# A change to a kernel

A Trainium2 kernel in raw Bass. Each change is traced through the code before it is run; then its result is given, and at the end why.

## The inputs

From the reference program:

~~~python
kernel_name = 'mk_gps_d2_gnn_r8_4cd360'
~~~

The reference program's inputs, by name, type and shape:

~~~text
x: float32 [1250, 512]
src: int32 [41250]
dst: int32 [41250]
L0_gnn_W_self: float32 [512, 512]
L0_gnn_W_neigh: float32 [512, 512]
L0_gnn_bias: float32 [512]
L0_gnn_gamma: float32 [512]
L0_gnn_beta: float32 [512]
L0_mix_Wq: float32 [512, 512]
L0_mix_bq: float32 [512]
L0_mix_Wk: float32 [512, 512]
L0_mix_bk: float32 [512]
L0_mix_Wv: float32 [512, 512]
L0_mix_bv: float32 [512]
L0_ffn_w_gate: float32 [1408, 512]
L0_ffn_w_up: float32 [1408, 512]
L0_ffn_w_down: float32 [512, 1408]
L1_gnn_W_l: float32 [512, 512]
L1_gnn_b_l: float32 [512]
L1_gnn_W_r: float32 [512, 512]
L1_gnn_gamma: float32 [512]
L1_gnn_beta: float32 [512]
L1_mix_w_qkv: float32 [512, 1536]
L1_mix_proj_mat: float32 [8, 64, 64]
L1_mix_w_proj: float32 [512, 512]
L1_mix_b_proj: float32 [512]
L1_ffn_w_gating: float32 [512, 16]
L1_ffn_w1: float32 [16, 512, 256]
L1_ffn_w2: float32 [16, 256, 512]
~~~

## The kernel

This version passes the check below. Parts that the changes do not touch are left out, as marked.

~~~python
from contextlib import ExitStack, contextmanager
import concourse.bass as bass
from concourse import mybir
F32, F16, I32 = mybir.dt.float32, mybir.dt.float16, mybir.dt.int32
ALU, ACT, AX = mybir.AluOpType, mybir.ActivationFunctionType, mybir.AxisListType
ds = bass.ds
N, D, E = 1250, 512, 41250
TP, NT = 125, 10
KT = D // 128
CHUNKS = [(0, 418), (418, 416), (834, 416)]
H, DH = 8, 64
FFN, FT = 1408, 11
NE, HID, CAP = 16, 256, 312
CT = CAP // 3
SLOTS = NE * CAP
A_SCALE, W_SCALE = 16.0, 64.0
UNSCALE = 1.0 / (A_SCALE * W_SCALE)
EPS = 1e-5
PASSES = [(0, 0), (0, 1), (1, 0)]
EC, ER = 128, E // 128
NCH = 384
SEG = 12
RING = 6
SHARE = 4
BASE = 4096.0
HS = N // 2
HW = 314
ONE_COL = 626
Q_BANKS = [(2, 3), (0, 1)]
PER_SEG = 1 + SEG - SEG // SHARE
EXACT = 2048
class Own:
    def __init__(self, eng, sem):
        self.eng, self.sem, self.base, self.k = eng, sem, 0, 0
    def mark(self, ins):
        ins.then_inc(self.sem, 1)
        self.k += 1
        return self.base + self.k
    def after(self, mark):
        self.eng.wait_ge(self.sem, mark)
    def step(self, ins):
        self.after(self.mark(ins))
    @contextmanager
    def loop(self, count, marks):
        base = self.base + self.k
        with self.eng.Fori(0, count) as i:
            self.base, self.k = i * marks + base, 0
            yield i
            assert self.k == marks, (self.k, marks)
        self.base, self.k = base + count * marks, 0
class Banks:
    def __init__(self, full, free):
        self.full, self.free, self.before, self.uses, self.count = full, free, {}, {}, [0] * 8
    def stage(self, name, uses):
        self.before[name], self.uses[name] = list(self.count), uses
        for b, n in uses.items():
            self.count[b] += n
    def acquire(self, eng, stage, b, k):
        eng.wait_ge(self.free[b], k + (self.before[stage][b] + 1))
    def filled(self, eng, stage, b, k):
        eng.wait_ge(self.full[b], k + (self.before[stage][b] + 1))
    def emptied(self, eng, stage, b, k):
        eng.wait_ge(self.free[b], k + (self.before[stage][b] + 2))
    def after_products(self, eng, stage):
        for b, n in self.uses[stage].items():
            eng.wait_ge(self.full[b], self.before[stage][b] + n)
    def after_evacuation(self, eng, stage):
        for b, n in self.uses[stage].items():
            eng.wait_ge(self.free[b], self.before[stage][b] + n + 1)
def gps_two_layers(nc, t, out):
    ctx = ExitStack()
    with ctx:
# ... lines 73 to 75 left out
        def region(name, size):
            nonlocal top
            start[name] = top
            top += size + (-size) % 32
            assert top <= nc.sbuf_usable_end, (name, top)
        def at(name, shape, dt, where, offset=0):
            return nc.alloc_sbuf_tensor_at(name, shape, dt, offset=start[where] + offset)
# ... lines 83 to 85 left out
        X = at("X", [TP, NT, D], F32, "X")
        XN = at("XN", [TP, NT, D], F32, "XN")
        XK = at("XK", [TP, 2, NT, D], F16, "XK")
        XT = at("XT", [128, 2, KT, N], F16, "XT")
        MT = at("MT", [128, 2, KT, N], F16, "MT")
        AT = at("AT", [TP, 2, NT, N], F16, "AT")
        W = [at(f"W{s}", [128, 2, 2048], F16, "W", 8192 * s) for s in range(3)]
        STG = [at(f"STG{s}", [128, 2048], F32, "STG", 8192 * s) for s in range(2)]
        def rows(s):
            return W[s][:, :, :].rearrange("p a (k o) -> p a k o", k=KT)
        BC = at("BC", [TP, 6, D], F32, "BC")
        BQ, BV, BIAS, GAMMA, BETA, BPROJ = (BC[:, n, :] for n in range(6))
        QT = at("QT", [128, KT, N], F32, "XN")
        EK = at("EK", [TP, NT, D], F32, "AT")
        V = at("V", [TP, NT, KT, 130], F32, "AT", 20480)
        QW = at("QW", [TP, 2, 2, D], F32, "AT", 20480)
        CTX = at("CTX", [128, KT, 128], F32, "AT", 41280)
        KTOP = at("KTOP", [TP, D], F32, "AT", 43328)
        KDIAG = at("KDIAG", [128, KT, 128], F32, "AT", 45376)
        IDX = at("IDX", [128, 2, 3, EC], I32, "MT", 17408)
        IDXF = at("IDXF", [128, 2, 3, EC], F32, "MT")
        SRC, SRCV, DST, SRCB = (at(n, [128, NCH], F32, "MT", 5024 + 1536 * k) for k, n in enumerate(("SRC", "SRCV", "DST", "SRCB")))
        DREL = at("DREL", [128, 2, NCH], F16, "MT", 11168)
        I2 = at("I2", [TP, 2, 2, HW], I32, "MT")
        TMP = at("TMP", [128, 3, EC], F32, "MT", 12704)
        ONEHOT_D = at("ONEHOT_D", [128, 2, SEG, 128], F16, "MT", 14240)
        ONEHOT_S = at("ONEHOT_S", [128, RING, 2 * HW], F16, "XN")
        AWAY = at("AWAY", [128, ONE_COL], F32, "XN", 7552)
        ACC = [at(f"ACC{n}", [TP, 2, 2 * HW], F32, "XN", 10080 + 5024 * n) for n in range(2)]
        ACCI = [at(f"ACCI{n}", [TP, 2, 2 * HW], I32, "XN", 10080 + 5024 * n) for n in range(2)]
        RANGE = at("RANGE", [128, 2, 3, NT, 3], F32, "AT", 47424)
        LH = at("LH", [TP, 2, 2 * HW], I32, "W", 16384)
        DG = at("DG", [128, N], F32, "XN")
        DIAG = at("DIAG", [TP, NT, TP], F32, "XN", 5024)
        MTMP = at("MTMP", [128, 2, 3, 418], F32, "XN", 10048)
        STEPS = at("STEPS", [1, NT, 32], F32, "AT", 48160)
        HT = at("HT", [128, 2, FT, N], F16, "XN")
        GATED = at("GATED", [128, 3, 418], F32, "XN", 55008)
        WD = at("WD", [128, 2, FT, D], F16, "W")
        GU = at("GU", [128, 2, 2, 2, KT * 128], F16, "BC")
        MAG = at("MAG", [128, 3, 512], F32, "AT", 25024)
        TERN = at("TERN", [128, 3, 512], F16, "AT", 31168)
        QUANT = at("QUANT", [128, 2, 3, 512], F32, "AT", 34240)
        XN2 = at("XN2", [TP, NT, D], F32, "AT", 25024)
        G = at("G", [128, KT, N], F32, "AT")
        QP = at("QP", [128, KT, N], F32, "AT", 20000)
        PTMP = at("PTMP", [128, 3, 418], F32, "AT", 40000)
        OW = at("OW", [TP, 2, D], F32, "AT", 45024)
        QF = at("QF", [128, KT, N], F32, "XK", 320)
        KF = at("KF", [128, KT, N], F32, "MT", 352)
        KP = at("KP", [TP, NT, D], F32, "XK", 320)
        V1 = at("V1", [TP, NT, KT, 130], F32, "XN")
        PB = at("PB", [128, KT, 128], F32, "BC")
        KVB = at("KVB", [128, KT, 130], F32, "BC", 2048)
        IDNS = at("IDNS", [128, 128], F32, "BC", 4128)
        WG = at("WG", [128, KT * NE], F32, "BC", 4640)
        WGS = at("WGS", [128, 2, KT, NE], F16, "BC", 4896)
        GSTATS = at("GSTATS", [128, KT, 3, 6], F32, "BC", 5152)
        GMV = at("GMV", [128, KT, 2], F32, "BC", 5440)
        GCOL = at("GCOL", [128, 4, KT], F32, "BC", 5472)
        ZERO = at("ZERO", [128, 512], F32, "STG", 1536 * 4)
        XET = at("XET", [128, 2, 2, KT, CAP], F16, "XK")
        XE = at("XE", [CT, 2, 3, D], F32, "MT")
        HTMP = at("HTMP", [128, 2, 2 * CAP], F32, "AT")
        HH = at("HH", [128, 2, 2, 2, CAP], F16, "AT", 4992)
        EO = at("EO", [CT, 2, 3, D], F32, "AT", 9984)
        GATHER = at("GATHER", [TP, 4, D], F32, "AT", 22272)
        ROUTE = at("ROUTE", [TP, 12, NT, NE], F32, "AT", 30464)
        CARRY = at("CARRY", [TP, NT + 1, 2 * NE], F32, "AT", 38144)
        MASK = at("MASK", [TP, NT, 2, NE], F16, "AT", 39584)
        TOK = at("TOK", [TP, 12, NT], F32, "AT", 40224)
        SIDX = at("SIDX", [TP, 2, NT], I32, "AT", 40736)
        GIDX = at("GIDX", [TP, 2, NT], I32, "AT", 40832)
        EBASE = at("EBASE", [TP, 2, NE], F32, "AT", 40928)
        DUMP = at("DUMP", [TP, 2, NT], F32, "AT", 41088)
        slots_in = nc.dram_tensor("slots_in", [SLOTS + 2 * N, D], F32).ap()
        slots_out = nc.dram_tensor("slots_out", [SLOTS, D], F32).ap()
        counts_low_kept = nc.dram_tensor("counts_low_kept", [TP, NT, N], F16).ap()
        used = [0]
        def small(name, shape, dt):
            size = mybir.dt.size(dt) if hasattr(mybir.dt, "size") else {F32: 4, F16: 2, I32: 4}[dt]
            for n in shape[1:]:
                size *= n
            x = at(name, shape, dt, "C", used[0])
            used[0] += size + (-size) % 32
            assert used[0] <= 7168, name
            return x
        IDN = small("IDN", [128, 128], F32)
        ONES = small("ONES", [128, 128], F32)
        ONES16 = small("ONES16", [128, 128], F16)
        TRI16 = small("TRI16", [128, 128], F16)
        IOTA_S = small("IOTA_S", [128, ONE_COL], F16)
        IOTA_D = small("IOTA_D", [128, 128], F16)
        STATS = small("STATS", [TP, NT, 6], F32)
        MV = small("MV", [TP, NT, 2], F32)
        STD = small("STD", [TP, NT], F32)
        RSTD = small("RSTD", [TP, NT], F32)
        SM8 = small("SM8", [TP, 2, 3, H], F32)
        COL = small("COL", [128, 8, KT], F32)
        KSUM3 = small("KSUM3", [128, KT, 3], F32)
        KMX = small("KMX", [128, 3], F32)
        BK, BL, G1, B1, KMAX, KBIAS, KSUM, KREC = (COL[:, n, :] for n in range(8))
        VALUES = small("VALUES", [128, SEG], F32)
        FAR = small("FAR", [1, 2], F32)
        FARI = small("FARI", [1, 1], I32)
        DEG = small("DEG", [TP, NT], F32)
        RDEG = small("RDEG", [TP, NT], F32)
        THR = small("THR", [128, NT], F32)
        CID = small("CID", [128, 2, 3], F32)
        RED = small("RED", [128, 2, 3], F32)
        LOHI = small("LOHI", [128, 2, NT], F32)
        LOHIR = small("LOHIR", [128, 2, NT], F32)
        PLAN = small("PLAN", [1, 3, NT + 1], F32)
        MULT = small("MULT", [1, 32], F32)
        PLANI = small("PLANI", [1, 3, NT + 1], I32)
        EPSC = small("EPSC", [128, 1], F32)
        EPSA = small("EPSA", [128, 1], F32)
        EPSW = small("EPSW", [128, 1], F32)
        PS = ctx.enter_context(nc.psum_tensor("PS", [128, 8, 512], F32))
        B = [PS[:, b, :] for b in range(8)]
        def sem(name):
            return ctx.enter_context(nc.semaphore(name))
        bank_full = [sem(f"bank{b}_full") for b in range(8)]
        bank_free = [sem(f"bank{b}_free") for b in range(8)]
        bk = Banks(bank_full, bank_free)
# ... lines 211 to 229 left out
        high_split = sem("high_split")
# ... lines 231 to 252 left out
        NU = len(units)
        unit_slot = [0, 1, 2, 0, 1, 0, 1, 2, 0, 1, 2]
        last_use = {3: "mix_k", 4: "mix_q", 5: "down", 6: "down", 7: "down", 8: "gnn1", 9: "gnn1", 10: "qk1"}
        def stage_slot(n):
            return n % 2 if n < 5 else (n + 1) % 2
        def staged_count(n):
            return 16 * sum(stage_slot(m) == stage_slot(n) for m in range(min(n, NU) + 1)) if n < NU else None
        def plan(eng, T):
            lo = eng.value_load(PLANI[0:1, 0, T:T + 1], min_val=0, max_val=ER)
            n = eng.value_load(PLANI[0:1, 1, T:T + 1], min_val=1, max_val=(ER + SEG) // SEG + 1)
            before = eng.value_load(PLANI[0:1, 2, T:T + 1], min_val=0, max_val=NT * ((ER + SEG) // SEG + 1))
            return lo, n, before
# ... lines 265 to 276 left out
        slots_loaded = [sem(f"slots_loaded{n}") for n in range(2)]
# ... lines 278 to 282 left out
        def expert_staged(e, par):
            slot = (par + NU + 1) % 2
            return 16 * sum(stage_slot(m) == slot for m in range(NU)) + 32 * (e // 2 + 1)
        def stored_count(e, par):
            return 16 * (e // 2)
        def scale_use(n, a):
            stage, n = ("scale0", 0) if isinstance(n, int) and n == 0 else ("ffn_scale", n - 1)
            return (stage, 7, n) if a == 1 else (stage, 6, n * 2 + a // 2)
        block = ctx.enter_context(nc.Block())
        @block.sync
        def _(sp):
# ... lines 294 to 296 left out
            def load_weight(n):
                sl = stage_slot(n)
                sp.dma_start(STG[sl][:, :].rearrange("p (k o) -> p k o", k=KT), units[n].rearrange("(k p) o -> p k o", p=128))\
                  .then_inc(staged[sl], 16)
# ... lines 301 to 349 left out
            for n in range(7, NU):
                sp.wait_ge(weight_ready, n - 1)
                load_weight(n)
            def load_expert(e, par):
                st = STG[(par + NU + 1) % 2]
                sp.wait_ge(weight_ready, e + (NU - 1))
                sp.dma_start(st[:, 0:1024].rearrange("p (k h) -> p k h", k=KT), t["L1_ffn_w1"][ds(e, 1), :, :].rearrange("a (k p) h -> p (a k) h", p=128))\
                  .then_inc(staged[(par + NU + 1) % 2], 16)
                sp.dma_start(st[:, 1024:2048].rearrange("p (k d) -> p k d", k=2), t["L1_ffn_w2"][ds(e, 1), :, :].rearrange("a (k p) d -> p (a k) d", p=128))\
                  .then_inc(staged[(par + NU + 1) % 2], 16)
            def load_slots(e, par):
                if not isinstance(e, int):
                    bk.filled(sp, "slots_T", 2, e - 2)
                sp.dma_start(XE[:, par, :, :], slots_in[ds(e * CAP, CAP), :].rearrange("(c p) d -> p c d", p=CT)).then_inc(slots_loaded[par], 16)
            def store_slots(e, par):
                bk.emptied(sp, "expert", 7, e)
                sp.dma_start(slots_out[ds(e * CAP, CAP), :].rearrange("(c p) d -> p c d", p=CT), EO[:, par, :, :]).then_inc(outs_stored[par], 16)
            for par in range(2):
                load_expert(par, par)
            sp.wait_ge(scattered, 16 * 2 * NT)
            for par in range(2):
                load_slots(par, par)
            with sp.Fori(0, NE // 2 - 1) as i:
                for par in range(2):
                    load_expert(i * 2 + (par + 2), par)
                    load_slots(i * 2 + (par + 2), par)
                    store_slots(i * 2 + par, par)
            for par in range(2):
                store_slots(NE - 2 + par, par)
            for i in range(NT):
                sp.wait_ge(y_ready, i + 1)
                sp.dma_start(out[i * TP:(i + 1) * TP, :], X[:, i, :]).then_inc(stored, 16)
            sp.wait_ge(stored, 16 * NT)
        @block.gpsimd
        def _(pool):
# ... lines 385 to 406 left out
            def prescale(n):
                st = STG[stage_slot(n)]
                pool.wait_ge(staged[stage_slot(n)], staged_count(n))
                g.tensor_scalar(st[:, :], st[:, :], W_SCALE, 1.0, ALU.mult, ALU.mult).then_inc(prescaled, 1)
            def split_low(n):
                prescale(n)
                pool.wait_ge(high_split, n + 1)
                w = W[unit_slot[n]]
                g.tensor_tensor(w[:, 1, :], STG[stage_slot(n)][:, :], w[:, 0, :], ALU.subtract)\
                 .then_inc(weight_ready, 1)
            def keep_low(done, XN):
                with pool.Fori(0, NT) as i:
                    pool.wait_ge(xk_high, i + (done + 1))
                    g.tensor_tensor(XK[:, 1, ds(i, 1), :], XN[:, ds(i, 1), :], XK[:, 0, ds(i, 1), :], ALU.subtract).then_inc(xk_low, 1)
            split_low(0)
            keep_low(0, XN)
# ... lines 423 to 452 left out
            def quantise(n, par):
                pool.wait_ge(ternary, n + 1)
                g.tensor_tensor(QUANT[:, par, :, :], TERN[:, :, :], QUANT[:, par, :, :], ALU.mult)\
                 .then_inc(quantised, 1)
            def quantised_low(n, par):
                pool.wait_ge(ffn_high, n * 2 + 2)
                own.mark(g.tensor_tensor(GU[:, par, :, 1, :], QUANT[:, par, 0:2, :], GU[:, par, :, 0, :], ALU.subtract))
                g.tensor_tensor(WD[:, 1, ds(n, 1), :], QUANT[:, par, 2:3, :], WD[:, 0, ds(n, 1), :], ALU.subtract).then_inc(ffn_low, 1)
            quantise(0, 0)
            quantise(1, 1)
# ... lines 463 to 480 left out
            for n in range(5, NU):
                split_low(n)
            bk.after_products(pool, "proj")
            g.iota(EBASE[:, 0, :], [[CAP, NE]], base=0, channel_multiplier=0, allow_small_or_imprecise_dtypes=True).then_inc(route_consts, 1)
            g.iota(EBASE[:, 1, :], [[-1, NE]], base=NE, channel_multiplier=0, allow_small_or_imprecise_dtypes=True).then_inc(route_consts, 1)
            g.iota(DUMP[:, :, :], [[1, 2], [2 * TP, NT]], base=SLOTS, channel_multiplier=2, allow_small_or_imprecise_dtypes=True).then_inc(route_consts, 1)
            def expert_low(e, par):
                pool.wait_ge(high_split, e + (NU + 1))
                g.tensor_tensor(W[par][:, 1, :], STG[(par + NU + 1) % 2][:, :], W[par][:, 0, :], ALU.subtract)\
                 .then_inc(weight_ready, 1)
            expert_low(0, 0)
            expert_low(1, 1)
            pool.wait_ge(places_ready, 2)
            pool.wait_ge(zero_stored, 16)
            for i in range(NT):
                for c in range(2):
                    g.indirect_dma_start(out=slots_in, out_offset=bass.IndirectOffsetOnAxis(ap=SIDX[:, c, i:i + 1], axis=0),
                                         in_=XN[:, i, :], in_offset=None).then_inc(scattered, 16)
            with pool.Fori(0, NE // 2 - 1) as i:
                for u in range(2):
                    expert_low(i * 2 + (u + 2), u)
            for u in range(2):
                pool.wait_ge(outs_stored[u], 16 * (NE // 2))
            for n in range(2 * NT):
                if n >= 4:
                    pool.wait_ge(half_added if n % 2 == 0 else y_ready, (n - 4) // 2 + 1)
                g.indirect_dma_start(out=GATHER[:, n % 4, :], out_offset=None, in_=slots_out,
                                     in_offset=bass.IndirectOffsetOnAxis(ap=GIDX[:, n % 2, n // 2:n // 2 + 1], axis=0))\
                 .then_inc(gathered[n % 4], 16)
        @block.scalar
        def _(act):
            s = nc.scalar
            own = Own(act, act_own)
            def split_high(n):
                act.wait_ge(prescaled, n + 1)
                if n in last_use:
                    bk.after_products(act, last_use[n])
                s.activation(W[unit_slot[n]][:, 0, :], STG[stage_slot(n)][:, :], ACT.Copy).then_inc(high_split, 1)
            def std_of(n, half, ready):
                rows = slice(half * NT // 2, (half + 1) * NT // 2)
                s.activation(STD[:, rows], MV[:, rows, 1], ACT.Sqrt, bias=EPSA[:TP, :], scale=A_SCALE ** -2).then_inc(ready, 1)
            def keep_high(n, XN=XN):
                with act.Fori(0, NT // 2) as i:
                    act.wait_ge(xn_ready, i + n)
                    s.activation(XK[:, 0, ds(i + (n - 1) % NT, 1), :], XN[:, ds(i + (n - 1) % NT, 1), :], ACT.Copy).then_inc(xk_high, 1)
            def transposed_high(stage):
                with act.Fori(0, 2) as i:
                    for u in range(NT // 2):
                        bk.filled(act, stage, u, i)
                        s.activation(XT[:, 0, :, ds(i * (N // 2) + u * TP, TP)],
                                     B[u][:, 0:KT * TP].rearrange("p (k n) -> p k n", k=KT), ACT.Copy).then_inc(xt_high, 1)
            def stds(n):
                for half in range(2):
                    act.wait_ge(var_ready, 2 * n + half + 1)
                    std_of(n, half, std_ready)
# ... lines 536 to 545 left out
            with act.Fori(0, NT // 2) as i:
                for u in range(2):
                    act.wait_ge(k_seen, i * 2 + (u + 2))
                    s.activation(EK[:, ds(i * 2 + u, 1), :], B[6 + u][:TP, :].unsqueeze(1), ACT.Copy, scale=UNSCALE).then_inc(bank_free[6 + u], 1)
            act.wait_ge(edges_loaded, 97)
            s.activation(IDXF[:, :, :, :], IDX[:, :, :, :], ACT.Copy).then_inc(edges_float, 1)
            bk.filled(act, "mix_kbias", 7, 0)
            s.activation(KTOP[:, :], B[7][:TP, :], ACT.Copy).then_inc(kbias_ready, 1)
            act.wait_ge(kbias_ready, 1)
            act.sem_inc(bank_free[7], 1)
            bk.after_evacuation(act, "mix_k")
            def q_exps(i):
                for u in range(2):
                    act.wait_ge(q_shifted, i * 2 + (u + 1))
                    s.activation(QW[:, i % 2, u, :], QW[:, i % 2, u, :], ACT.Exp).then_inc(q_exp, 1)
# ... lines 561 to 576 left out
            def counts_high_part(T):
                for b in range(3):
                    n = min(4, NT - 4 * b)
                    bk.filled(act, "counts_T", b, T)
                    s.activation(AT[:, 0, 4 * b:4 * b + n, T * TP:(T + 1) * TP], B[b][:TP, 0:n * TP].rearrange("p (s d) -> p s d", s=n),
                                 ACT.Copy).then_inc(counts_high, 1)
            def as_integers(f):
                act.wait_ge(onehot_free, f * SEG + RING)
                act.wait_ge(lohi_ready, f + 1)
                s.activation(I2[:, ds((f + 1) % 2, 1), :, :].rearrange("p a h c -> p (a h) c"),
                             PS[:TP, ds((f + 1) % 2 * 2 + 4, 2), 0:HW], ACT.Copy).then_inc(seg_int, 1)
            act.wait_ge(plan_ready, 1)
            act.sem_inc(act_onehot_ready, 1)
# ... lines 590 to 610 left out
            def means_high(stage):
                with act.Fori(0, KT // 2) as i:
                    for u in range(2):
                        for c, (lo, n) in enumerate(CHUNKS):
                            bk.emptied(act, stage, 3 * u + c, i)
                            s.activation(MT[:, 0, ds(i * 2 + u, 1), lo:lo + n], MTMP[:, u, c:c + 1, 0:n], ACT.Copy)\
                             .then_inc(mean_high, 1)
            means_high("agg0")
            def magnitudes(n, par):
                if not (isinstance(n, int) and n == 0):
                    act.wait_ge(ternary, n)
                act.wait_ge(ffn_staged[par], (n // 2) * 48 + 48 if isinstance(n, int) else n)
                s.activation(MAG[:, :, :].rearrange("p a c -> p (a c)"), STG[(par + 1) % 2][:, 0:1536], ACT.Abs).then_inc(magnitude, 1)
            def scale_rows(n, par):
                for a in range(3):
                    b = (6, 7, 6)[a]
                    bk.filled(act, *scale_use(n, a))
                    if a == 0 and not (isinstance(n, int) and n < 2):
                        act.wait_ge(ffn_low, n - 1)
                    s.activation(QUANT[:, par, a, :], B[b][:, :], ACT.Identity, bias=EPSW[:, :], scale=W_SCALE / 128)\
                     .then_inc(bank_free[b], 1)
            def quantised_high(n, par):
                act.wait_ge(quantised, n + 1)
                s.activation(GU[:, par, :, 0, :], QUANT[:, par, 0:2, :], ACT.Copy).then_inc(ffn_high, 1)
                s.activation(WD[:, 0, ds(n, 1), :], QUANT[:, par, 2:3, :], ACT.Copy).then_inc(ffn_high, 1)
            def gates(j):
                for c, (lo, n) in enumerate(CHUNKS):
                    bk.filled(act, "ffn", c, j)
                    if not (isinstance(j, int) and j == 0):
                        act.wait_ge(hidden_done, j * 3 + (c + 1 - 3))
                    s.activation(GATED[:, c, 0:n], B[c][:, 0:n], ACT.Silu, scale=UNSCALE).then_inc(bank_free[c], 1)
                for c, (lo, n) in enumerate(CHUNKS):
                    bk.emptied(act, "ffn", 3 + c, j)
                    s.activation(HT[:, 0, ds(j, 1), lo:lo + n], GATED[:, c:c + 1, 0:n], ACT.Copy).then_inc(hidden_high, 1)
            act.wait_ge(counts_spilled, 16)
            bk.after_products(act, "agg0")
# ... lines 647 to 649 left out
            act.wait_ge(quantised, 1)
            s.activation(GU[:, 0, :, 0, :], QUANT[:, 0, 0:2, :], ACT.Copy).then_inc(ffn_high, 1)
            for half in range(2):
                act.wait_ge(gnn_var, half + 1)
# ... lines 654 to 656 left out
            bk.after_products(act, "gnn0")
            s.activation(WD[:, 0, 0:1, :], QUANT[:, 0, 2:3, :], ACT.Copy).then_inc(ffn_high, 1)
            scale_rows(1, 1)
            transposed_high("ln1_T")
# ... lines 661 to 703 left out
            def parts_T(stage, banks):
                with act.Fori(0, NT // 2) as i:
                    for u in range(2):
                        bk.filled(act, stage, banks[u], i)
                        s.activation(XT[:, 0, :, ds(i * (2 * TP) + u * TP, TP)],
                                     B[banks[u]][:, 0:KT * TP].rearrange("p (k n) -> p k n", k=KT), ACT.Copy,
                                     scale=A_SCALE).then_inc(xt_high, 1)
            parts_T("att_T", (6, 7))
            act.wait_ge(route_loaded, 16)
            s.activation(WGS[:, 0, :, :].rearrange("p k e -> p (k e)"), WG[:, :], ACT.Copy, scale=W_SCALE).then_inc(wg_high, 1)
            def expert_high(e, par):
                act.wait_ge(expert_prescaled, e + 1)
                if isinstance(e, int) and e < 2:
                    bk.after_products(act, "v1")
                else:
                    for b in (5, 6, 7):
                        bk.filled(act, "expert", b, e - 2)
                s.activation(W[par][:, 0, :], STG[(par + NU + 1) % 2][:, :], ACT.Copy).then_inc(high_split, 1)
            expert_high(0, 0)
            expert_high(1, 1)
            stds(3)
            transposed_high("ln3_T")
            act.wait_ge(gate_exp_in, 1)
            s.activation(ROUTE[:, 0, :, :], ROUTE[:, 0, :, :], ACT.Exp).then_inc(gate_exp, 1)
            def slots_high_parts(e, par):
                for b in range(3):
                    bk.filled(act, "slots_T", b, e)
                    s.activation(XET[:, par, 0, :, b * CT:(b + 1) * CT], B[b][:, 0:KT * CT].rearrange("p (k n) -> p k n", k=KT),
                                 ACT.Copy).then_inc(slots_high, 1)
            def relus(e, par):
                for m in range(2):
                    bk.filled(act, "hidden", 3 + m, e)
                    s.activation(HTMP[:, par, m * CAP:(m + 1) * CAP], B[3 + m][:, 0:CAP], ACT.Relu, scale=UNSCALE * A_SCALE)\
                     .then_inc(bank_free[3 + m], 1)
                for m in range(2):
                    bk.emptied(act, "hidden", 3 + m, e)
                s.activation(HH[:, par, 0, :, :].rearrange("p m c -> p (m c)"), HTMP[:, par, :], ACT.Copy).then_inc(relu_high, 1)
            def first_out(e, par):
                bk.filled(act, "expert", 5, e)
                if not (isinstance(e, int) and e < 2):
                    act.wait_ge(outs_stored[par], stored_count(e, par))
                s.activation(EO[:, par, 0, :], B[5][:CT, :], ACT.Copy, scale=UNSCALE).then_inc(bank_free[5], 1)
            slots_high_parts(0, 0)
            for e in range(NE):
                relus(e, e % 2)
                if e + 1 < NE:
                    slots_high_parts(e + 1, (e + 1) % 2)
                first_out(e, e % 2)
                if e + 2 < NE:
                    expert_high(e + 2, e % 2)
        @block.tensor
        def _(pe):
            te = nc.tensor
            for b in range(8):
                pe.sem_inc(bank_free[b], 1)
            pe.wait_ge(consts_made, 12)
            def sum_products(dst, pairs):
                for n, (a, b) in enumerate(pairs):
                    last = te.matmul(dst, a, b, start=(n == 0), stop=(n == len(pairs) - 1))
                return last
            def normed_T(stage, done, XN=XN):
                for i in range(NT):
                    pe.wait_ge(xn_ready, done + i + 1)
                    b = i % (NT // 2)
                    bk.acquire(pe, stage, b, i // (NT // 2))
                    for k in range(KT):
                        last = te.transpose(B[b][:, k * TP:(k + 1) * TP], XN[:, i, k * 128:(k + 1) * 128],
                                            IDN[:TP, :TP])
                    last.then_inc(bank_full[b], 1)
            def by_token(stage, banks, terms, weights_done=0):
                with pe.Fori(0, NT // 2) as i:
                    for u in range(2):
                        bk.acquire(pe, stage, banks[u], i)
                        sum_products(B[banks[u]][:TP, :], [
                            (a[:, pa, k, ds(i * (2 * TP) + u * TP, TP)], w[:, pw, k, :])
                            for a, w, kt in terms for k in range(kt) for pa, pw in PASSES
                        ]).then_inc(bank_full[banks[u]], 1)
            def by_feature(stage, banks, m, terms, use):
                for c, (lo, n) in enumerate(CHUNKS):
                    bk.acquire(pe, stage, banks[c], use)
                    sum_products(B[banks[c]][:, 0:n], [
                        (w[:, pw, k, m * 128:(m + 1) * 128], a[:, pa, k, lo:lo + n])
                        for a, w in terms for k in range(KT) for pw, pa in PASSES
                    ]).then_inc(bank_full[banks[c]], 1)
# ... lines 788 to 805 left out
            def q_pair(i):
                for u in range(2):
                    b = Q_BANKS[i % 2][u]
                    bk.acquire(pe, "mix_q", b, i // 2)
                    sum_products(B[b][:TP, :], [
                        (XT[:, pa, k, (2 * i + u) * TP:(2 * i + u + 1) * TP], rows(1)[:, pw, k, :])
                        for k in range(KT) for pa, pw in PASSES
                    ]).then_inc(bank_full[b], 1)
# ... lines 814 to 843 left out
            def counts_transposes(T):
                pe.wait_ge(deg_ready, T + 1)
                for b in range(3):
                    bk.acquire(pe, "counts_T", b, T)
                    for j in range(min(4, NT - 4 * b)):
                        sb = 4 * b + j
                        last = te.transpose(B[b][:TP, j * TP:(j + 1) * TP], ACC[T % 2][:, sb // 5, sb % 5 * TP:(sb % 5 + 1) * TP],
                                            IDN[:TP, :TP])
                    last.then_inc(bank_full[b], 1)
# ... lines 853 to 873 left out
            def degrees(stage, done):
                pe.wait_ge(diag_ready, done + 1)
                for b, (lo, n) in enumerate(CHUNKS):
                    bk.acquire(pe, stage, b, 0)
                    te.matmul(B[b][:, 0:n], ONES[:TP, :], DIAG[:, :, :].rearrange("p a b -> p (a b)")[:, lo:lo + n], start=True,
                              stop=True).then_inc(bank_full[b], 1)
# ... lines 880 to 886 left out
                            def products(pa, pb, first, last):
                                for sb in range(NT):
                                    ins = te.matmul(B[3 * u + c][:, 0:n], XK[:, pa, sb, ds(i * 256 + 128 * u, 128)], AT[:, pb, sb, lo:lo + n],
                                                    start=first and sb == 0, stop=last and sb == NT - 1, skip_group_check=True)
                                return ins
# ... lines 892 to 902 left out
            def scale_sum(n, a):
                b = (6, 7, 6)[a]
                pe.wait_ge(magnitude, n + 1)
                bk.acquire(pe, *scale_use(n, a))
                te.matmul(B[b][:, :], ONES[:, :], MAG[:, a, :], start=True, stop=True).then_inc(bank_full[b], 1)
# ... lines 908 to 977 left out
            def att_transposes(i):
                pe.wait_ge(att_ready, i + 1)
                bk.acquire(pe, "att_T", 6 + i % 2, i // 2)
                for k in range(KT):
                    last = te.transpose(B[6 + i % 2][:, k * TP:(k + 1) * TP], OW[:, i % 2, k * 128:(k + 1) * 128], IDN[:TP, :TP])
                last.then_inc(bank_full[6 + i % 2], 1)
# ... lines 984 to 991 left out
            att_transposes(NT - 1)
            pe.wait_ge(weight_ready, NU)
            pe.wait_ge(gnn1_done, KT)
            bk.after_evacuation(pe, "att_T")
# ... lines 996 to 1016 left out
            for b, lhs in ((5, TRI16), (6, ONES16)):
                bk.acquire(pe, "places", b, 0)
                te.matmul(B[b][:TP, 0:NT * 2 * NE], lhs[:TP, :TP], MASK[:, :, :, :].rearrange("p t c e -> p (t c e)"), start=True, stop=True)\
                  .then_inc(bank_full[b], 1)
            def slots_transposes(e, par):
                pe.wait_ge(slots_loaded[par], (e // 2 + 1) * 16)
                for b in range(3):
                    bk.acquire(pe, "slots_T", b, e)
                    for k in range(KT):
                        last = te.transpose(B[b][:, k * CT:(k + 1) * CT], XE[:, par, b, k * 128:(k + 1) * 128], IDN[:CT, :CT])
                    last.then_inc(bank_full[b], 1)
            def hidden(e, par):
                pe.wait_ge(weight_ready, e + (NU + 1))
                for b in range(3):
                    bk.emptied(pe, "slots_T", b, e)
                w1 = W[par][:, :, 0:1024].rearrange("p a (k h) -> p a k h", k=KT)
                for m in range(2):
                    bk.acquire(pe, "hidden", 3 + m, e)
                    sum_products(B[3 + m][:, 0:CAP], [
                        (w1[:, pw, k, m * 128:(m + 1) * 128], XET[:, par, pa, k, :]) for k in range(KT) for pw, pa in PASSES
                    ]).then_inc(bank_full[3 + m], 1)
            def expert_out(e, par):
                pe.wait_ge(relu_low, e + 1)
                w2 = W[par][:, :, 1024:2048].rearrange("p a (k d) -> p a k d", k=2)
                for c in range(3):
                    bk.acquire(pe, "expert", 5 + c, e)
                    sum_products(B[5 + c][:CT, :], [
                        (HH[:, par, pa, k, c * CT:(c + 1) * CT], w2[:, pw, k, :]) for k in range(2) for pa, pw in PASSES
                    ]).then_inc(bank_full[5 + c], 1)
            slots_transposes(0, 0)
            for e in range(NE):
                hidden(e, e % 2)
                if e + 1 < NE:
                    slots_transposes(e + 1, (e + 1) % 2)
                expert_out(e, e % 2)
        @block.vector
        def _(dve):
            v = nc.vector
            own = Own(dve, dve_own)
            def heads(x):
                return x.rearrange("p (h d) -> p h d", h=H)
            def stats(i, x):
                return v.bn_stats(STATS[:, i, :], x[:, i, :])
            def mean_var(half, ready):
                for i in range(half * NT // 2, (half + 1) * NT // 2):
                    last = v.bn_aggr(MV[:, i, :], STATS[:, i, :])
                    if i % (NT // 2) < NT // 2 - 1:
                        m = own.mark(last)
                last.then_inc(ready, 1)
                own.after(m)
            def norm(stage, n, evacuate=None, XN=XN):
                for half in range(2):
# ... lines 1069 to 1084 left out
                    with dve.Fori(0, NT // 2) as i:
                        tile = ds(i + tiles[0], 1)
                        v.tensor_scalar(XN[:, tile, :], X[:, tile, :], MV[:, tile, 0:1].rearrange("p a b -> p (a b)"), RSTD[:, tile],
                                        ALU.subtract, ALU.mult).then_inc(xn_ready, 1)
                transposed_low(stage, n)
            def transposed_low(stage, n):
                with dve.Fori(0, 2) as i:
                    for u in range(NT // 2):
                        dve.wait_ge(xt_high, i * (NT // 2) + (NT * (n + (n == 3)) + u + 1))
                        cols = ds(i * (N // 2) + u * TP, TP)
                        v.scalar_tensor_tensor(XT[:, 1, :, cols], B[u][:, 0:KT * TP].rearrange("p (k n) -> p k n", k=KT),
                                               1.0, XT[:, 0, :, cols], ALU.mult, ALU.subtract).then_inc(bank_free[u], 1)
            def add_products(stage, b0):
                def evacuate(i):
                    b = b0 + i % 2
                    bk.filled(dve, stage, b, i // 2)
                    v.scalar_tensor_tensor(X[:, i, :], B[b][:TP, :], UNSCALE, X[:, i, :], ALU.mult, ALU.add).then_inc(bank_free[b], 1)
                    return lambda: bk.emptied(dve, stage, b, i // 2)
                return evacuate
# ... lines 1104 to 1129 left out
            def q_shift(i):
# ... lines 1131 to 1141 left out
                for u in range(2):
                    v.tensor_tensor(heads(qw[:, u, :]), heads(qw[:, u, :]), SM8[:, u, 0, :].unsqueeze(2).to_broadcast([TP, H, DH]),
                                    ALU.subtract).then_inc(q_shifted, 1)
            q_shift(0)
            for i in range(NT // 2):
# ... lines 1147 to 1165 left out
            def per_tile(x):
                return x.unsqueeze(1).to_broadcast([128, NT, 3])
# ... lines 1168 to 1211 left out
            def unpack(f):
                dve.wait_ge(seg_int, f + 2)
                dve.wait_ge(acc_added, f + 1)
                both = I2[:, ds((f + 1) % 2, 1), :, :].rearrange("p a h c -> p (a h c)")
                v.tensor_scalar(LH[:, 0, :], both, int(BASE) - 1, None, ALU.bitwise_and).then_inc(dve_free, 1)
                v.tensor_scalar(LH[:, 1, :], both, 12, None, ALU.logical_shift_right).then_inc(lohi_ready, 1)
            def counts_low(T):
                for b in range(3):
                    n = min(4, NT - 4 * b)
                    dve.wait_ge(counts_high, 3 * T + b + 1)
                    cols = slice(T * TP, (T + 1) * TP)
                    v.scalar_tensor_tensor(AT[:, 1, 4 * b:4 * b + n, cols], B[b][:TP, 0:n * TP].rearrange("p (s d) -> p s d", s=n),
                                           1.0, AT[:, 0, 4 * b:4 * b + n, cols], ALU.mult, ALU.subtract).then_inc(bank_free[b], 1)
# ... lines 1225 to 1272 left out
            def ternaries(n, par):
                w = STG[(par + 1) % 2][:, 0:1536].rearrange("p (a c) -> p a c", a=3)
                for a in (2, 1):
                    bk.emptied(dve, *scale_use(n, a))
                if not (isinstance(n, int) and n == 0):
                    dve.wait_ge(quantised, n)
                own.mark(v.scalar_tensor_tensor(MAG[:, :, :], QUANT[:, par, :, :], 0.5 / W_SCALE, w, ALU.mult, ALU.is_lt))
                own.step(v.scalar_tensor_tensor(TERN[:, :, :], QUANT[:, par, :, :], -0.5 / W_SCALE, w, ALU.mult, ALU.is_gt))
                v.tensor_tensor(TERN[:, :, :], MAG[:, :, :], TERN[:, :, :], ALU.subtract).then_inc(ternary, 1)
# ... lines 1282 to 1313 left out
            def hiddens(j):
                for c, (lo, n) in enumerate(CHUNKS):
                    bk.filled(dve, "ffn", 3 + c, j)
                    bk.emptied(dve, "ffn", c, j)
                    v.scalar_tensor_tensor(GATED[:, c, 0:n], B[3 + c][:, 0:n], UNSCALE * A_SCALE, GATED[:, c, 0:n], ALU.mult, ALU.mult)\
                     .then_inc(bank_free[3 + c], 1)
                for c, (lo, n) in enumerate(CHUNKS):
                    dve.wait_ge(hidden_high, j * 3 + (c + 1))
                    v.tensor_tensor(HT[:, 1, ds(j, 1), lo:lo + n], GATED[:, c:c + 1, 0:n], HT[:, 0, ds(j, 1), lo:lo + n], ALU.subtract)\
                     .then_inc(hidden_done, 1)
# ... lines 1324 to 1389 left out
            def expert_prescale(e, par):
                st = STG[(par + NU + 1) % 2]
                dve.wait_ge(staged[(par + NU + 1) % 2], expert_staged(e, par))
                v.tensor_scalar(st[:, :], st[:, :], W_SCALE, None, ALU.mult).then_inc(expert_prescaled, 1)
            def att_low(i):
                b, cols = 6 + i % 2, slice(i * TP, (i + 1) * TP)
                dve.wait_ge(xt_high, 3 * NT + i + 1)
                v.scalar_tensor_tensor(XT[:, 1, :, cols], B[b][:, 0:KT * TP].rearrange("p (k n) -> p k n", k=KT), A_SCALE,
                                       XT[:, 0, :, cols], ALU.mult, ALU.subtract).then_inc(bank_free[b], 1)
# ... lines 1399 to 1417 left out
            v.scalar_tensor_tensor(WGS[:, 1, :, :].rearrange("p k e -> p (k e)"), WG[:, :], W_SCALE, WGS[:, 0, :, :].rearrange("p k e -> p (k e)"),
                                   ALU.mult, ALU.subtract).then_inc(wg_ready, 1)
            dve.wait_ge(bproj_added, NT)
            norm("ln3_T", 3, add_products("proj", 0))
            R = [ROUTE[:, n, :, :] for n in range(12)]
            K = [TOK[:, n, :] for n in range(12)]
            def by_expert(x):
                return x.unsqueeze(2).to_broadcast([TP, NT, NE])
            def by_tokens(x):
                return x.unsqueeze(1).to_broadcast([TP, NT, NE])
# ... lines 1428 to 1430 left out
            own.step(v.tensor_reduce(K[0], R[0], AX.X, ALU.max))
            v.tensor_tensor(R[0], R[0], by_expert(K[0]), ALU.subtract).then_inc(gate_exp_in, 1)
            dve.wait_ge(gate_exp, 1)
            own.step(v.tensor_reduce(K[0], R[0], AX.X, ALU.add))
# ... lines 1435 to 1470 left out
            for c in range(2):
# ... lines 1472 to 1484 left out
                dve.wait_ge(places_ready, c + 1)
            def slots_low(e, par):
                for b in range(3):
                    dve.wait_ge(slots_high, e * 3 + (b + 1))
                    cols = slice(b * CT, (b + 1) * CT)
                    v.scalar_tensor_tensor(XET[:, par, 1, :, cols], B[b][:, 0:KT * CT].rearrange("p (k n) -> p k n", k=KT), 1.0,
                                           XET[:, par, 0, :, cols], ALU.mult, ALU.subtract).then_inc(bank_free[b], 1)
            def relu_lows(e, par):
                dve.wait_ge(relu_high, e + 1)
                v.tensor_tensor(HH[:, par, 1, :, :].rearrange("p m c -> p (m c)"), HTMP[:, par, :], HH[:, par, 0, :, :].rearrange("p m c -> p (m c)"),
                                ALU.subtract).then_inc(relu_low, 1)
            def outs(e, par):
                if not (isinstance(e, int) and e < 2):
                    dve.wait_ge(outs_stored[par], stored_count(e, par))
                for c in (1, 2):
                    bk.filled(dve, "expert", 5 + c, e)
                    if c == 2:
                        bk.emptied(dve, "expert", 5, e)
                    v.tensor_scalar(EO[:, par, c, :], B[5 + c][:CT, :], UNSCALE, None, ALU.mult).then_inc(bank_free[5 + c], 1)
            slots_low(0, 0)
            for e in range(NE):
                relu_lows(e, e % 2)
                if e + 1 < NE:
                    slots_low(e + 1, (e + 1) % 2)
                if e + 2 < NE:
                    expert_prescale(e + 2, e % 2)
                outs(e, e % 2)
            for i in range(NT):
                for c in range(2):
                    n = 2 * i + c
                    dve.wait_ge(gathered[n % 4], 16 * (n // 4 + 1))
                    if c:
                        dve.wait_ge(half_added, i + 1)
                    v.scalar_tensor_tensor(X[:, i, :], GATHER[:, n % 4, :], K[2 + c][:, i:i + 1], X[:, i, :], ALU.mult, ALU.add)\
                     .then_inc(y_ready if c else half_added, 1)
def arrange(inputs):
    import numpy as np
# ... lines 1522 to 1532 left out
def kernel(**inputs):
    import concourse.bacc as bacc
    from concourse import mybir as mb
    from concourse.bass_utils import run_bass_kernel_spmd
    nc = bacc.Bacc("TRN2", target_bir_lowering=False, num_devices=1)
    arrays = {f"in_{k}_dram": a for k, a in arrange(inputs).items()}
    t = {k[3:-5]: nc.dram_tensor(k, a.shape, mb.dt.from_np(a.dtype), kind="ExternalInput").ap() for k, a in arrays.items()}
    out = nc.dram_tensor("out_dram", (N, D), F32, kind="ExternalOutput").ap()
    gps_two_layers(nc, t, out)
    return run_bass_kernel_spmd(nc, [arrays], core_ids=[0]).results[0]["out_dram"]
~~~

## The check

Each version is built for the chip and then run in the instruction-level simulator with its race detector on. The run must end, and the outputs must be finite and agree with the reference within bounds. A version can fail by a data race, a semaphore race, a deadlock, NaN or inf, wrong values, a read of memory that it has not written, or a refusal by the build. The simulator fills memory that was never written with NaN and refuses most reads of bytes that still belong to an earlier tile.

## Change 1, to the kernel above

~~~diff
--- before.py
+++ after.py
@@ -484,21 +484,20 @@
             g.iota(EBASE[:, 0, :], [[CAP, NE]], base=0, channel_multiplier=0, allow_small_or_imprecise_dtypes=True).then_inc(route_consts, 1)
             g.iota(EBASE[:, 1, :], [[-1, NE]], base=NE, channel_multiplier=0, allow_small_or_imprecise_dtypes=True).then_inc(route_consts, 1)
             g.iota(DUMP[:, :, :], [[1, 2], [2 * TP, NT]], base=SLOTS, channel_multiplier=2, allow_small_or_imprecise_dtypes=True).then_inc(route_consts, 1)
-            def expert_low(e, par):
+            def expert_low(e):
                 pool.wait_ge(high_split, e + (NU + 1))
-                g.tensor_tensor(W[par][:, 1, :], STG[(par + NU + 1) % 2][:, :], W[par][:, 0, :], ALU.subtract)\
+                g.tensor_tensor(W[e % 3][:, 1, :], STG[(e + NU + 1) % 2][:, :], W[e % 3][:, 0, :], ALU.subtract)\
                  .then_inc(weight_ready, 1)
-            expert_low(0, 0)
-            expert_low(1, 1)
+            for e in range(3):
+                expert_low(e)
             pool.wait_ge(places_ready, 2)
             pool.wait_ge(zero_stored, 16)
             for i in range(NT):
                 for c in range(2):
                     g.indirect_dma_start(out=slots_in, out_offset=bass.IndirectOffsetOnAxis(ap=SIDX[:, c, i:i + 1], axis=0),
                                          in_=XN[:, i, :], in_offset=None).then_inc(scattered, 16)
-            with pool.Fori(0, NE // 2 - 1) as i:
-                for u in range(2):
-                    expert_low(i * 2 + (u + 2), u)
+            for e in range(3, NE):
+                expert_low(e)
             for u in range(2):
                 pool.wait_ge(outs_stored[u], 16 * (NE // 2))
             for n in range(2 * NT):
@@ -711,20 +710,20 @@
             parts_T("att_T", (6, 7))
             act.wait_ge(route_loaded, 16)
             s.activation(WGS[:, 0, :, :].rearrange("p k e -> p (k e)"), WG[:, :], ACT.Copy, scale=W_SCALE).then_inc(wg_high, 1)
-            def expert_high(e, par):
+            def expert_high(e):
                 act.wait_ge(expert_prescaled, e + 1)
-                if isinstance(e, int) and e < 2:
-                    bk.after_products(act, "v1")
+                if e < 3:
+                    bk.after_products(act, "v1" if e < 2 else "proj")
                 else:
-                    for b in (5, 6, 7):
-                        bk.filled(act, "expert", b, e - 2)
-                s.activation(W[par][:, 0, :], STG[(par + NU + 1) % 2][:, :], ACT.Copy).then_inc(high_split, 1)
-            expert_high(0, 0)
-            expert_high(1, 1)
+                    bk.filled(act, "expert", 7, e - 3)
+                s.activation(W[e % 3][:, 0, :], STG[(e + NU + 1) % 2][:, :], ACT.Copy).then_inc(high_split, 1)
+            expert_high(0)
+            expert_high(1)
             stds(3)
             transposed_high("ln3_T")
             act.wait_ge(gate_exp_in, 1)
             s.activation(ROUTE[:, 0, :, :], ROUTE[:, 0, :, :], ACT.Exp).then_inc(gate_exp, 1)
+            expert_high(2)
             def slots_high_parts(e, par):
                 for b in range(3):
                     bk.filled(act, "slots_T", b, e)
@@ -744,13 +743,16 @@
                     act.wait_ge(outs_stored[par], stored_count(e, par))
                 s.activation(EO[:, par, 0, :], B[5][:CT, :], ACT.Copy, scale=UNSCALE).then_inc(bank_free[5], 1)
             slots_high_parts(0, 0)
+            relus(0, 0)
+            slots_high_parts(1, 1)
             for e in range(NE):
-                relus(e, e % 2)
                 if e + 1 < NE:
-                    slots_high_parts(e + 1, (e + 1) % 2)
+                    relus(e + 1, (e + 1) % 2)
+                if e + 2 < NE:
+                    slots_high_parts(e + 2, e % 2)
                 first_out(e, e % 2)
-                if e + 2 < NE:
-                    expert_high(e + 2, e % 2)
+                if e + 3 < NE:
+                    expert_high(e + 3)
         @block.tensor
         def _(pe):
             te = nc.tensor
@@ -1029,7 +1031,7 @@
                 pe.wait_ge(weight_ready, e + (NU + 1))
                 for b in range(3):
                     bk.emptied(pe, "slots_T", b, e)
-                w1 = W[par][:, :, 0:1024].rearrange("p a (k h) -> p a k h", k=KT)
+                w1 = W[e % 3][:, :, 0:1024].rearrange("p a (k h) -> p a k h", k=KT)
                 for m in range(2):
                     bk.acquire(pe, "hidden", 3 + m, e)
                     sum_products(B[3 + m][:, 0:CAP], [
@@ -1037,17 +1039,20 @@
                     ]).then_inc(bank_full[3 + m], 1)
             def expert_out(e, par):
                 pe.wait_ge(relu_low, e + 1)
-                w2 = W[par][:, :, 1024:2048].rearrange("p a (k d) -> p a k d", k=2)
+                w2 = W[e % 3][:, :, 1024:2048].rearrange("p a (k d) -> p a k d", k=2)
                 for c in range(3):
                     bk.acquire(pe, "expert", 5 + c, e)
                     sum_products(B[5 + c][:CT, :], [
                         (HH[:, par, pa, k, c * CT:(c + 1) * CT], w2[:, pw, k, :]) for k in range(2) for pa, pw in PASSES
                     ]).then_inc(bank_full[5 + c], 1)
             slots_transposes(0, 0)
+            hidden(0, 0)
+            slots_transposes(1, 1)
             for e in range(NE):
-                hidden(e, e % 2)
                 if e + 1 < NE:
-                    slots_transposes(e + 1, (e + 1) % 2)
+                    hidden(e + 1, (e + 1) % 2)
+                if e + 2 < NE:
+                    slots_transposes(e + 2, e % 2)
                 expert_out(e, e % 2)
         @block.vector
         def _(dve):
@@ -1501,14 +1506,18 @@
                     if c == 2:
                         bk.emptied(dve, "expert", 5, e)
                     v.tensor_scalar(EO[:, par, c, :], B[5 + c][:CT, :], UNSCALE, None, ALU.mult).then_inc(bank_free[5 + c], 1)
+            expert_prescale(2, 0)
             slots_low(0, 0)
+            relu_lows(0, 0)
+            slots_low(1, 1)
             for e in range(NE):
-                relu_lows(e, e % 2)
                 if e + 1 < NE:
-                    slots_low(e + 1, (e + 1) % 2)
+                    relu_lows(e + 1, (e + 1) % 2)
                 if e + 2 < NE:
-                    expert_prescale(e + 2, e % 2)
+                    slots_low(e + 2, e % 2)
                 outs(e, e % 2)
+                if e + 3 < NE:
+                    expert_prescale(e + 3, (e + 1) % 2)
             for i in range(NT):
                 for c in range(2):
                     n = 2 * i + c
~~~

### Trace

1. The diff, hunk by hunk.
 - Pool, `expert_low`: W slot becomes `e % 3`, STG index `(e + NU + 1) % 2`. Experts 0, 1, 2 run before the `scattered` DMAs and 3..15 after, unrolled. Semaphores: `high_split`, `weight_ready`.
 - Activation, `expert_high`: `W[e % 3]`. Waits become "v1" (e<2), "proj" (e=2), or bank 7 of "expert" at e-3. `expert_high(2)` is added after the gate exp.
 - Activation loop: `relus` and `slots_high_parts` run one expert earlier, and `expert_high(e + 3)` closes each trip.
 - Tensor, `hidden` and `expert_out`: weights come from `W[e % 3]`; the loop is skewed by one expert.
 - Vector: `expert_prescale(2, 0)` comes before `slots_low(0, 0)`; the loop is skewed, with `expert_prescale(e + 3, (e + 1) % 2)` last.
 - No hunk touches the sync block.

2. Constants. `unit_slot` has 11 entries, so NU = 11 and expert e stages in `STG[(e + 12) % 2]`, that is e % 2. NT = 10, so `16 * 2 * NT` = 320. `weight_ready` is 11 after the units and 12 + e after expert e's low part. `high_split` follows the same numbering, so `expert_low(2)` waits for 2 + 12 = 14.

3. Does W slot 2 still hold something live when expert 2 is written? Slot 2 covers W bytes 16384..24575. `LH` and `WD` (22528 bytes) lie there, from layer 0, before unit 10 was put in the slot. `unit_slot[10]` is 2. The old code releases slots 0 and 1 by "v1", and the new code holds expert 2 behind `bk.after_products(act, "proj")`. The last unit's consumer lines are left out, but "proj" is the last weight product whose result `norm("ln3_T", 3, add_products("proj", 0))` takes. Nothing printed shows a later reader.

4. Is reuse of a W slot by expert e+3 guarded? `bk.filled(act, "expert", 7, e - 3)` waits for the third product of expert e-3. The banks of `expert_out` are issued 5, 6, 7, and the Trainium skill's TensorE page states that MATMULs start and complete in program order, so bank 7 full implies 5 and 6 are done. The hidden products of e-3 were issued earlier still. For e = 3, bank 7 use 0 releases W[0]. The low half follows through `high_split`. Closed.

5. Are HH, HTMP and XET, still two deep, overrun by the skew? For trip e = 0 the tensor queue runs hidden(1), slots_transposes(2), expert_out(0); trip 1 runs hidden(2), slots_transposes(3), expert_out(1). `relus(2)` needs hidden(2) full, which is issued after expert_out(0), so HH parity 0 has been read. expert_out(0) waited `relu_low` ≥ 1, so HTMP parity 0 has been read by the Vector engine too. `slots_high_parts(2)` writes XET parity 0 after slots_transposes(2) fills, which is issued after hidden(0). Both are guarded by the in-order completion cited in step 4.

6. The early part of the Pool stream, run by hand. The new order is

 `for e in range(3): expert_low(e)`, then `pool.wait_ge(places_ready, 2)`, `pool.wait_ge(zero_stored, 16)`, then twenty `g.indirect_dma_start(out=slots_in, ...)` each with `.then_inc(scattered, 16)`.

 expert_low(0) waits high_split 12 and expert_low(1) waits 13; `expert_high(0)` and `(1)` supply them from the first two loads. expert_low(2) waits 14. The question is whether 14 can be reached before any scatter is issued.

7. Following 14 backwards. The fourteenth increment comes from `expert_high(2)`, the eleven units and experts 0 and 1 giving 13. It begins with `act.wait_ge(expert_prescaled, e + 1)`, value 3. Increments 1 and 2 belong to experts 0 and 1. The third is the added `expert_prescale(2, 0)` on the Vector engine.

 That call waits `staged[0]` for `expert_staged(2, 0)`. Stage slots of units 0..10 are 0,1,0,1,0,0,1,0,1,0,1; six are in slot 0, giving 96. Then 32 * (2 // 2 + 1) = 64, so the wait is for 160. After `load_expert(0, 0)` the semaphore holds 96 + 32 = 128. The remaining 32 come only from the two DMAs of `load_expert(2, 0)`.

8. Where `load_expert(2, 0)` stands in the sync queue. The unchanged lines are: `for par in range(2): load_expert(par, par)`, then `sp.wait_ge(scattered, 16 * 2 * NT)`, then two `load_slots`, then the `sp.Fori` whose first call is `load_expert(i * 2 + (par + 2), par)`. So it is issued only after scattered ≥ 320. The Trainium skill's DMA page says that a semaphore wait happens on the issuing sequencer before dispatch, so the later load cannot go out around the wait.

9. Is `scattered` raised by anything else? The printed increments are the twenty scatters, 20 * 16 = 320, exactly the wait's value; `zero_stored` is a separate semaphore. All twenty stand after expert_low(2) on Pool. In the old code only expert_low(0) and (1) preceded them, and expert 2's split came after, so the scatter count was reachable.

10. The cycle therefore closes: Pool waits high_split 14; Activation waits expert_prescaled 3; Vector waits staged[0] 160; sync waits scattered 320; scattered waits for Pool. None depends on timing. The Vector engine has issued the places before `expert_prescale(2, 0)`, so `places_ready` is satisfied, but Pool never gets to that wait.

11. Could the tail of the engines break it? Activation stands in `expert_high(2)` and Vector in `expert_prescale(2, 0)`, both before `slots_low(0, 0)`. Tensor stands at `slots_transposes(0, 0)` on `slots_loaded[0]`, which sync issues after the same scattered wait. No queue can move.

12. Remaining places. `load_expert(e)` for e ≥ 2 waits weight_ready e + 10, which is expert e-2's split, so STG reuse is sound. `expert_prescale(e + 3, (e + 1) % 2)` has the parity of e + 3. The final trips stop at e + 3 = 15, and expert_low ends at 15 as well. `outs_stored` waits keep their counts. No race is met here.

13. Weighing. The W slot and double-buffer questions found no fault in printed lines. The hoist of expert_low(2) above the scatters, with the sync wait left in place before the third expert load, forms a five-queue wait cycle on every schedule. It is met before the experts' first products. The forecast is a run that stops for ever.

Verdict before the run: it deadlocks (chance of passing: 2 in 100).

### Result

The version deadlocked.

~~~text
DeadlockException: Deadlock detected!
simulate(): machine quiescent with 18 timeline(s) still parked — deadlock:
  core 0 I-10463: parked on SemWait { wait: SyncWait { sync_type: semaphore, id: 203, ant_name: Some("slots_loaded0"), wait_mode: sem_ge_imm, wait_value: Some(16), wait_reg: None }, receive_overhead_ns: 12 }
  core 0 I-1222: parked on SemWait { wait: SyncWait { sync_type: semaphore, id: 122, ant_name: Some("high_split"), wait_mode: sem_ge_imm, wait_value: Some(14), wait_reg: None }, receive_overhead_ns: 35 }
  core 0 I-15459: parked on SemWait { wait: SyncWait { sync_type: semaphore, id: 120, ant_name: Some("staged0"), wait_mode: sem_ge_imm, wait_value: Some(160), wait_reg: None }, receive_overhead_ns: 7 }
[cut]
~~~

## Trying a fix

Step 10 found this cycle: the parked `high_split` 14 is `expert_low(2)`, `staged0` 160 is `expert_prescale(2, 0)`, and `slots_loaded0` 16 is `slots_transposes(0, 0)`; the rest is cut. Pool must issue its scatters before `expert_low(2)`; moving that call leaves the sync queue's order intact.

~~~diff
--- before.py
+++ after.py
@@ -489,5 +489,5 @@
                 g.tensor_tensor(W[e % 3][:, 1, :], STG[(e + NU + 1) % 2][:, :], W[e % 3][:, 0, :], ALU.subtract)\
                  .then_inc(weight_ready, 1)
-            for e in range(3):
+            for e in range(2):
                 expert_low(e)
             pool.wait_ge(places_ready, 2)
@@ -497,5 +497,5 @@
                     g.indirect_dma_start(out=slots_in, out_offset=bass.IndirectOffsetOnAxis(ap=SIDX[:, c, i:i + 1], axis=0),
                                          in_=XN[:, i, :], in_offset=None).then_inc(scattered, 16)
-            for e in range(3, NE):
+            for e in range(2, NE):
                 expert_low(e)
             for u in range(2):
~~~

The scatters now need only experts 0 and 1, so `scattered` reaches 320 and `load_expert(2, 0)` can go out on `weight_ready` 12. Pool still issues all sixteen low parts in order. Later, `load_expert(3, 1)` follows `store_slots(0, 0)`, which `outs(0, 0)` releases before `expert_prescale(3, 1)`, so no second cycle appears. The remaining risk is a left-out reader of W slot 2, which the wait on "proj" likely covers. Chance of passing: 88 in 100.

The patched version passed the check.

The run confirms that the scatters no longer wait behind `expert_low(2)`; it was not run on a chip. The patch cures the fault and gives up one part of the change, expert 2's low split ahead of the scatters. By the code, `load_expert(2, 0)` could instead go ahead of the `scattered` wait (not run), so the try's "must" is too strict. The forecast's "likely covers" guessed at left-out readers of W slot 2; the pass shows no race there.

## Why change 1 failed

The deciding rule is queue order in the code: a wait holds everything behind it on its queue, so a wait must not stand ahead of the work that its own release needs. The Trainium skill's DMA page says that a DMA's semaphore wait is made on the issuing sequencer before dispatch, so a chip would hang too. Before the change only experts 0 and 1, loaded ahead of the sync queue's `scattered` wait, were split before the scatters.

The trace in hindsight. The verdict was right. Steps 6 to 9 decided it and hold. One false count: step 13, "five-queue wait cycle". The ring has four queues (Pool, Activation, Vector, sync), because `scattered` is raised by Pool itself; Tensor is parked outside it. Step 3 rested partly on left-out consumer lines of the last unit. The lines that raise `places_ready` are left out too, but step 10's claim follows from the printed `dve.wait_ge(places_ready, c + 1)`, which the Vector engine must pass before `expert_prescale(2, 0)`. The patched version keeps the three W slots and the skewed loops, and its pass supports steps 3 to 5 in the simulator only. No second fault showed.

To carry over. When work is moved ahead on a queue, follow each wait that it brings back, through every queue, to what releases it, and check that the release does not stand behind a wait met only by work placed after the moved wait.
